# A change to a kernel

A Trainium2 kernel in Tile. Each change is traced through the code before it is run; then its result is given, and at the end why.

## The inputs

From the reference program:

~~~python
kernel_name = 'mk_xattn_ffn_d2_seqx_r4_0a30f8'
~~~

The reference program's inputs, by name, type and shape:

~~~text
x: float32 [16, 112, 256]
ctx_1024: float32 [16, 375, 256]
mask_BxS_bk1: bool [16, 112]
L0_xattn_Wq: float32 [256, 1024]
L0_xattn_Wk: float32 [256, 1024]
L0_xattn_Wv: float32 [256, 1024]
L0_xattn_Wo: float32 [1024, 256]
L0_xattn_bo: float32 [256]
L0_ffn_gate_w: float32 [2, 256]
L0_ffn_w1: float32 [2, 256, 1024]
L0_ffn_b1: float32 [2, 1024]
L0_ffn_w2: float32 [2, 1024, 256]
L0_ffn_b2: float32 [2, 256]
L0_ffn_sw1: float32 [256, 1024]
L0_ffn_sb1: float32 [1024]
L0_ffn_sw2: float32 [1024, 256]
L0_ffn_sb2: float32 [256]
L1_ffn_weight_int8: int8 [256, 256]
L1_ffn_weight_scale: float32 [256, 1]
L1_ffn_bias: float32 [256]
~~~

## The kernel

This version passes the check below.

~~~python
from contextlib import ExitStack
import concourse.bass as bass
import concourse.tile as tile
from concourse import bass_isa, mybir
from concourse._compat import with_exitstack
from concourse.masks import make_identity
F32 = mybir.dt.float32
I32 = mybir.dt.int32
BF16 = mybir.dt.bfloat16
I8 = mybir.dt.int8
U8 = mybir.dt.uint8
AF = mybir.ActivationFunctionType
ALU = mybir.AluOpType
AX = mybir.AxisListType
PSUM = bass.MemoryType.PSUM
P = 128
B, S, D = 16, 112, 256
SK = 375
KC, NKC = 125, 3
H, DH = 16, 64
INNER = H * DH
HID = 1024
DC = D // P
MC = INNER // P
FC = HID // P
GB = 2
NG = B // GB
GT = GB * S
EPS_LN = 1e-5
EPS_Q = 1e-5
NEG_BIG = 1e9
QSCALE = DH ** -0.5
ESCALE = D ** -0.5
ROUND = 1.5 * 2.0**23
UN = 4
UD = INNER // UN
WARM = 4
RSQRT_SEED = 0x5F3759DF
@with_exitstack
def tile_kernel(
    ctx: ExitStack,
    tc: tile.TileContext,
    x,
    ctx_in,
    mask_t,
    wq,
    wk,
    wv,
    wo,
    bo,
    gate_wt,
    w1,
    b1_t,
    w2,
    b2_t,
    sw1,
    sb1_t,
    sw2,
    sb2_t,
    wi8_t,
    wscale,
    bias,
    out,
):
    nc = tc.nc
    ctx.enter_context(tc.manual_schedule(engines={mybir.EngineType.PE}))
    wpool = ctx.enter_context(tc.tile_pool(name="weights", bufs=1))
    const = ctx.enter_context(tc.tile_pool(name="const", bufs=1))
    ctxp = ctx.enter_context(tc.tile_pool(name="ctx", bufs=6))
    tmp = ctx.enter_context(tc.tile_pool(name="tmp", bufs=2))
    small = ctx.enter_context(tc.tile_pool(name="small", bufs=4))
    first_att = ExitStack()
    awpool = first_att.enter_context(tc.tile_pool(name="att_weights", bufs=1))
    act = first_att.enter_context(tc.tile_pool(name="act", bufs=2))
    ps_sc = ctx.enter_context(tc.tile_pool(name="ps_sc", bufs=2, space=PSUM))
    ps_pp = ctx.enter_context(tc.tile_pool(name="ps_pp", bufs=1, space=PSUM))
    ps_pa = ctx.enter_context(tc.tile_pool(name="ps_pa", bufs=1, space=PSUM))
    ps_gen = ctx.enter_context(tc.tile_pool(name="ps_gen", bufs=2, space=PSUM))
    def gen(name):
        return ps_gen.tile([P, 512], F32, tag="gen", name=name)
    def turned(name):
        return ps_pp.tile([P, 512], F32, tag="pp", name=name)
    xall = const.tile([S, B, D], F32, tag="x", name="x")
    xs = [xall[:, b, :] for b in range(B)]
    ctx_nat = {}
    def load_ctx(b, again=False):
        t = ctxp.tile([KC, NKC, D], F32, tag="ctx_nat", name=f"ctx{b}_{int(again)}", bufs=3)
        nc.sync.dma_start(out=t, in_=ctx_in[b].rearrange("(c p) d -> p c d", p=KC))
        ctx_nat[b] = t
    def weight(src, name, dma, parts=1, pool=wpool):
        rows, cols = src.shape
        t = pool.tile([P, rows // P, cols], F32, tag=name, name=name)
        view = src.rearrange("(c p) n -> p c n", p=P)
        step = cols // parts
        for i in range(parts):
            sl = slice(i * step, (i + 1) * step)
            dma.dma_start(out=t[:, :, sl], in_=view[:, :, sl])
        return t
    t = ctxp.tile([KC, NKC, D], F32, tag="ctx_nat", name="ctx0_0", bufs=3)
    view = ctx_in[0].rearrange("(c p) d -> p c d", p=KC)
    nc.sync.dma_start(out=t[:S], in_=view[:S])
    nc.scalar.dma_start(out=xall[:, 0:2, :], in_=x[0:2].rearrange("b s d -> s b d"))
    nc.sync.dma_start(out=t[S:], in_=view[S:])
    ctx_nat[0] = t
    first_w = {
        n: awpool.tile([P, DC, INNER], F32, tag=n, name=n) for n in ("wk", "wq", "wv")
    }
    for k in range(UN):
        sl = slice(k * UD, (k + 1) * UD)
        for n, src, dma in (("wk", wk, nc.sync), ("wq", wq, nc.scalar), ("wv", wv, nc.sync)):
            dma.dma_start(
                out=first_w[n][:, :, sl], in_=src.rearrange("(c p) n -> p c n", p=P)[:, :, sl]
            )
        if k == 1:
            load_ctx(1)
    wk_sb, wq_sb, wv_sb = (first_w[n] for n in ("wk", "wq", "wv"))
    idle = tmp.tile([P, SK], F32, tag="e", name="idle", bufs=2)
    nc.vector.memset(idle, 0.0)
    pi = gen("pi")
    for _ in range(WARM):
        nc.tensor.matmul(pi[:, :SK], idle[:, :P], idle, start=True, stop=True)
    ident = const.tile([P, P], F32, tag="ident", name="ident")
    make_identity(nc, ident)
    ident16 = const.tile([P, P], BF16, tag="ident16", name="ident16")
    nc.vector.tensor_copy(ident16, ident)
    ones = const.tile([1, P], F32, tag="ones", name="ones")
    nc.vector.memset(ones, 1.0)
    def row_to_all(src, name):
        t = const.tile([S, D], F32, tag=name, name=name)
        nc.gpsimd.dma_start(out=t, in_=src.partition_broadcast(S))
        return t
    def small_const(src, name, dtype=F32):
        t = const.tile(list(src.shape), dtype, tag=name, name=name)
        nc.gpsimd.dma_start(out=t, in_=src)
        return t
    nc.sync.dma_start(out=xall[:, 2:4, :], in_=x[2:4].rearrange("b s d -> s b d"))
    bo_bc = row_to_all(bo, "bo")
    gw_sb = small_const(gate_wt, "gate")
    b1_sb = small_const(b1_t, "b1")
    sb1_sb = small_const(sb1_t, "sb1")
    b2_sb = small_const(b2_t, "b2")
    sb2_sb = small_const(sb2_t, "sb2")
    mask_sb = small_const(mask_t, "mask", I32)
    ws_bc = row_to_all(wscale, "wscale")
    bias_bc = row_to_all(bias, "bias")
    wi8_sb = tmp.tile([P, DC, D // 4], I32, tag="m1", name="wi8")
    nc.gpsimd.dma_start(out=wi8_sb, in_=wi8_t.rearrange("(c p) n -> p c n", p=P))
    wo_sb = weight(wo, "wo", nc.sync, 1, awpool)
    nc.sync.dma_start(out=xall[:, 4:, :], in_=x[4:].rearrange("b s d -> s b d"))
    sw1_sb = weight(sw1, "sw1", nc.sync)
    sw2_sb = weight(sw2, "sw2", nc.sync)
    w1_sb = [None, None]
    w2_sb = [None, None]
    for e in (1, 0):
        w1_sb[e] = weight(w1[e], f"w1_{e}", nc.sync)
        w2_sb[e] = weight(w2[e], f"w2_{e}", nc.sync)
    b2sum = const.tile([P, DC], F32, tag="b2sum", name="b2sum")
    nc.vector.tensor_tensor(b2sum, b2_sb[:, 0, :], b2_sb[:, 1, :], ALU.add)
    nc.vector.tensor_tensor(b2sum, b2sum, sb2_sb, ALU.add)
    negb = const.tile([S, B], F32, tag="negb", name="negb")
    nc.vector.tensor_scalar(negb, mask_sb.bitcast(U8), 1.0, NEG_BIG, ALU.subtract, ALU.mult)
    wi_sb = const.tile([P, DC, D], BF16, tag="wi", name="wi")
    nc.vector.tensor_copy(wi_sb, wi8_sb.bitcast(I8))
    def rsqrt(v, n, name):
        y = small.tile([S, n], F32, tag=f"rs_y{n}", name=f"y_{name}")
        t = small.tile([S, n], F32, tag=f"rs_t{n}", name=f"t_{name}")
        nc.vector.tensor_scalar(
            y.bitcast(I32), v.bitcast(I32), 1, None, ALU.logical_shift_right
        )
        nc.vector.tensor_scalar(
            y.bitcast(I32), y.bitcast(I32), -1.0, float(RSQRT_SEED), ALU.mult, ALU.add
        )
        for _ in range(3):
            nc.vector.tensor_tensor(t, y, y, ALU.mult)
            nc.vector.scalar_tensor_tensor(t, t, -0.5, v, ALU.mult, ALU.mult)
            nc.vector.scalar_tensor_tensor(y, t, 1.5, y, ALU.add, ALU.mult)
        return y
    def stats(bs, name):
        n = len(bs)
        mv = small.tile([S, n, 2], F32, tag=f"mv{n}", name=f"mv_{name}")
        for i, b in enumerate(bs):
            st = small.tile([S, 6], F32, tag="bn", name=f"bn_{name}_{i}")
            nc.vector.bn_stats(st, xs[b])
            nc.vector.bn_aggr(mv[:, i, :], st)
        v = small.tile([S, n], F32, tag=f"var{n}", name=f"var_{name}")
        nc.vector.tensor_scalar(v, mv[:, :, 1], EPS_LN, None, ALU.add)
        return mv, rsqrt(v, n, name)
    def normalize(b, mv, rstd, i, name):
        xn = tmp.tile([S, D], F32, tag="xn", name=f"xn_{name}_{b}", bufs=4)
        nc.vector.tensor_scalar(
            xn, xs[b], mv[:, i, 0:1], rstd[:, i : i + 1], ALU.subtract, ALU.mult
        )
        return xn
    def transposed(dst, src, name):
        pt = gen(f"pt_{name}")
        for c in range(DC):
            nc.tensor.transpose(
                pt[:, c * S : (c + 1) * S], src[:, c * P : (c + 1) * P], ident[:S, :S]
            )
        nc.scalar.copy(dst, pt[:, : DC * S].rearrange("p (c s) -> p c s", c=DC))
    ctxT, kT, vv, qT, xT0 = {}, {}, {}, {}, {}
    def ctxT_part(b, dc):
        if dc == 0:
            ctxT[b] = ctxp.tile([P, DC, SK], F32, tag="ctxT", name=f"ctxT{b}")
        pt = gen(f"pc_{b}_{dc}")
        for c in range(NKC):
            nc.tensor.transpose(
                pt[:, c * KC : (c + 1) * KC],
                ctx_nat[b][:, c, dc * P : (dc + 1) * P],
                ident[:KC, :KC],
            )
        nc.vector.tensor_copy(ctxT[b][:, dc, :], pt[:, :SK])
    def make_kT(b, m):
        pk = gen(f"pk_{b}_{m}")
        for dc in range(DC):
            nc.tensor.matmul(
                pk[:, :SK],
                wk_sb[:, dc, m * P : (m + 1) * P],
                ctxT[b][:, dc, :],
                start=(dc == 0),
                stop=(dc == DC - 1),
            )
        t = act.tile([P, SK], F32, tag="kT", name=f"kT_{b}_{m}", bufs=4)
        nc.scalar.copy(t, pk[:, :SK])
        kT[b, m] = t
    def make_v(b, k, cs):
        if cs[0] == 0:
            vv[b, k] = act.tile([KC, NKC, UD], F32, tag="v", name=f"v_{b}_{k}", bufs=2)
        pv = gen(f"pv_{b}_{k}_{cs[0]}")
        for n, c in enumerate(cs):
            for dc in range(DC):
                nc.tensor.matmul(
                    pv[:KC, n * UD : (n + 1) * UD],
                    ctxT[b][:, dc, c * KC : (c + 1) * KC],
                    wv_sb[:, dc, k * UD : (k + 1) * UD],
                    start=(dc == 0),
                    stop=(dc == DC - 1),
                )
        n = len(cs)
        nc.vector.tensor_copy(
            vv[b, k][:, cs[0] : cs[0] + n, :],
            pv[:KC, : n * UD].rearrange("p (c n) -> p c n", c=n),
        )
    norm0 = {}
    def q_norm(g):
        bs = range(g * GB, (g + 1) * GB)
        mv, rstd = stats(bs, f"l0_{g}")
        norm0[g] = [normalize(b, mv, rstd, i, "l0") for i, b in enumerate(bs)]
        for b in bs:
            nc.gpsimd.tensor_tensor(xs[b], xs[b], bo_bc, ALU.add)
    def q_turn(g, i):
        if i == 0:
            xT0[g] = act.tile([P, DC, GT], F32, tag="xT0", name=f"xT0_{g}", bufs=1)
        transposed(xT0[g][:, :, i * S : (i + 1) * S], norm0[g][i], f"x0_{g}_{i}")
    def make_q(g, m):
        pq = gen(f"pq_{g}_{m}")
        for dc in range(DC):
            nc.tensor.matmul(
                pq[:, :GT],
                wq_sb[:, dc, m * P : (m + 1) * P],
                xT0[g][:, dc, :],
                start=(dc == 0),
                stop=(dc == DC - 1),
            )
        t = act.tile([P, GT], F32, tag="qT", name=f"qT_{g}_{m}", bufs=MC + 2)
        if m % 2:
            nc.vector.tensor_scalar(t, pq[:, :GT], QSCALE, None, ALU.mult)
        else:
            nc.scalar.mul(t, pq[:, :GT], QSCALE)
        qT[g, m] = t
    probs, pTs, oT = {}, {}, {}
    def scores(u):
        b, k = divmod(u, UN)
        g, i = divmod(b, GB)
        tiles = []
        for j2 in range(2):
            m = 2 * k + j2
            sc = ps_sc.tile([P, 2, 512], F32, tag="sc", name=f"sc_{b}_{m}")
            for j in range(2):
                r = slice(j * DH, (j + 1) * DH)
                nc.tensor.matmul(
                    sc[:S, j, :SK],
                    qT[g, m][r, i * S : (i + 1) * S],
                    kT[b, m][r, :],
                    start=True,
                    stop=True,
                )
            tiles.append(sc)
        out_ps = []
        for j2, sc in enumerate(tiles):
            m = 2 * k + j2
            nmax = small.tile([S, 2], F32, tag="nmax", name=f"nmax_{b}_{m}")
            nc.vector.tensor_reduce(nmax, sc[:S, :, :SK], AX.X, ALU.max, negate=True)
            den = small.tile([S, 2], F32, tag="den", name=f"den_{b}_{m}")
            ps = []
            for j in range(2):
                p = act.tile([S, SK], F32, tag="p", name=f"p_{b}_{m}_{j}", bufs=6)
                nc.scalar.activation(
                    p, sc[:S, j, :SK], AF.Exp, bias=nmax[:, j : j + 1], accum_out=den[:, j : j + 1]
                )
                ps.append(p)
            rden = small.tile([S, 2], F32, tag="rden", name=f"rden_{b}_{m}")
            nc.vector.reciprocal(rden, den)
            for j in range(2):
                nc.gpsimd.tensor_scalar(ps[j], ps[j], rden[:, j : j + 1], None, ALU.mult)
            out_ps += ps
        probs[u] = out_ps
    def probs_T(p, name, on_act, pool, tag, bufs):
        pt = turned(f"pp_{name}")
        for c in range(NKC):
            nc.tensor.transpose(
                pt[:KC, c * S : (c + 1) * S], p[:, c * KC : (c + 1) * KC], ident[:S, :S]
            )
        t = pool.tile([KC, NKC * S], F32, tag=tag, name=f"pT_{name}", bufs=bufs)
        if on_act:
            nc.scalar.copy(t, pt[:KC, : NKC * S])
        else:
            nc.vector.tensor_copy(t, pt[:KC, : NKC * S])
        return t
    def unit_T(u, h):
        b, k = divmod(u, UN)
        pTs[u, h] = probs_T(probs[u][h], f"{b}_{k}_{h}", h % 2 == 0, act, "pT", 8)
    def weighted(u):
        b, k = divmod(u, UN)
        if k == 0:
            oT[b] = act.tile([P, MC, S], F32, tag="oT", name=f"oT_{b}")
        pa = ps_pa.tile([P, 512], F32, tag="pa", name=f"pa_{b}_{k}")
        for j2 in range(2):
            for c in range(NKC):
                for j in range(2):
                    h = 2 * j2 + j
                    nc.tensor.matmul(
                        pa[j * DH : (j + 1) * DH, j2 * S : (j2 + 1) * S],
                        vv[b, k][:, c, h * DH : (h + 1) * DH],
                        pTs[u, h][:, c * S : (c + 1) * S],
                        start=(c == 0),
                        stop=(c == NKC - 1),
                    )
        nc.vector.tensor_copy(
            oT[b][:, 2 * k : 2 * k + 2, :],
            pa[:, : 2 * S].rearrange("p (c s) -> p c s", c=2),
        )
    ffn_in, norm1 = {}, {}
    def attention_out(b):
        po = gen(f"po_{b}")
        for m in range(MC):
            nc.tensor.matmul(
                po[:S, :D], oT[b][:, m, :], wo_sb[:, m, :], start=(m == 0), stop=(m == MC - 1)
            )
        nc.vector.tensor_tensor(xs[b], po[:S, :D], xs[b], ALU.add)
        mv, rstd = stats([b], f"l1_{b}")
        norm1[b] = normalize(b, mv, rstd, 0, "l1")
    def ffn_turn(b):
        g, i = divmod(b, GB)
        if i == 0:
            ffn_in[g] = [
                tmp.tile([P, DC, GT], F32, tag=f"ffn_x{k}", name=f"ffn_x{k}_{g}") for k in range(2)
            ]
        xT, m1T = ffn_in[g]
        sl = slice(i * S, (i + 1) * S)
        xn = norm1[b]
        transposed(xT[:, :, sl], xn, f"x1_{b}")
    def gate(b):
        g, i = divmod(b, GB)
        xT, m1T = ffn_in[g]
        sl = slice(i * S, (i + 1) * S)
        xn = norm1[b]
        pg = gen(f"pg_{b}")
        for dc in range(DC):
            nc.tensor.matmul(
                pg[:S, :2], xT[:, dc, sl], gw_sb[:, dc, :], start=(dc == 0), stop=(dc == DC - 1)
            )
        gs = small.tile([S, 2], F32, tag="gs", name=f"gs_{b}")
        nc.vector.tensor_copy(gs, pg[:S, :2])
        second = small.tile([S, 1], F32, tag="second", name=f"second_{b}")
        nc.vector.tensor_tensor(second, gs[:, 1:2], gs[:, 0:1], ALU.is_gt)
        m1 = tmp.tile([S, D], F32, tag="m1", name=f"m1_{b}")
        nc.gpsimd.tensor_scalar(m1, xn, second, None, ALU.mult)
        norm1[b] = m1
    def ffn_turn_masked(b):
        g, i = divmod(b, GB)
        transposed(ffn_in[g][1][:, :, i * S : (i + 1) * S], norm1[b], f"m1_{b}")
    class Experts:
        def __init__(self, g):
            self.g, self.n, self.before = g, 0, None
            self.acc = None
            xT, m1T = ffn_in[g]
            self.steps = []
            for k, (src, wa, ba, wb) in enumerate(
                (
                    (xT, sw1_sb, sb1_sb, sw2_sb),
                    (m1T, w1_sb[1], b1_sb[:, 1, :], w2_sb[1]),
                    (xT, w1_sb[0], b1_sb[:, 0, :], w2_sb[0]),
                )
            ):
                self.steps += [(k, f, src, wa, ba, wb) for f in range(FC)]
        def second_layer(self, n, hT):
            _, f, _, _, _, wb = self.steps[n]
            for dc in range(DC):
                nc.tensor.matmul(
                    self.acc[:, dc, :GT],
                    wb[:, f, dc * P : (dc + 1) * P],
                    hT,
                    start=(n == 0),
                    stop=(n == len(self.steps) - 1),
                )
        def run(self, count):
            g = self.g
            if self.acc is None:
                self.acc = ps_sc.tile([P, 2, 512], F32, tag="sc", name=f"acc_{g}")
            for _ in range(count):
                n = self.n
                if n == len(self.steps):
                    return
                k, f, src, wa, ba, wb = self.steps[n]
                if k == 2 and f == 0:
                    xT, m1T = ffn_in[g]
                    nc.gpsimd.tensor_tensor(xT, xT, m1T, ALU.subtract)
                ph = gen(f"ph_{g}_{n}")
                for dc in range(DC):
                    nc.tensor.matmul(
                        ph[:, :GT],
                        wa[:, dc, f * P : (f + 1) * P],
                        src[:, dc, :],
                        start=(dc == 0),
                        stop=(dc == DC - 1),
                    )
                hT = tmp.tile([P, GT], F32, tag="hT", name=f"hT_{g}_{n}", bufs=3)
                if n % 2:
                    nc.vector.tensor_scalar(hT, ph[:, :GT], ba[:, f : f + 1], 0.0, ALU.add, ALU.max)
                else:
                    nc.scalar.activation(hT, ph[:, :GT], AF.Relu, bias=ba[:, f : f + 1])
                if self.before is not None:
                    self.second_layer(n - 1, self.before)
                self.before = hT
                self.n += 1
        def end(self):
            g = self.g
            self.second_layer(len(self.steps) - 1, self.before)
            yT = []
            for dc in range(DC):
                t = tmp.tile([P, GT], F32, tag="hT", name=f"yT_{g}_{dc}", bufs=3)
                nc.scalar.activation(t, self.acc[:, dc, :GT], AF.Identity, bias=b2sum[:, dc : dc + 1])
                yT.append(t)
            self.yT = yT
        def add(self):
            g, yT = self.g, self.yT
            for i in range(GB):
                b = g * GB + i
                py = gen(f"py_{b}")
                for dc in range(DC):
                    nc.tensor.transpose(
                        py[:S, dc * P : (dc + 1) * P], yT[dc][:, i * S : (i + 1) * S], ident
                    )
                nc.vector.tensor_tensor(xs[b], py[:S, :D], xs[b], ALU.add)
            mv, rstd = stats(range(g * GB, (g + 1) * GB), f"l2_{g}")
            for i in range(GB):
                norm2[g * GB + i] = normalize(g * GB + i, mv, rstd, i, "l2")
    norm2, xT2, es, rdens, aT = {}, {}, {}, {}, {}
    def second_1(b):
        xT2[b] = tmp.tile([P, DC, S], F32, tag="xT2", name=f"xT2_{b}")
        transposed(xT2[b], norm2[b], f"x2_{b}")
    def second_2(b):
        pe = gen(f"pe_{b}")
        for dc in range(DC):
            nc.tensor.matmul(
                pe[:S, :SK], xT2[b][:, dc, :], ctxT[b][:, dc, :], start=(dc == 0), stop=(dc == DC - 1)
            )
        e = tmp.tile([S, SK], F32, tag="e", name=f"e_{b}", bufs=2)
        nc.vector.tensor_scalar(e, pe[:S, :SK], ESCALE, negb[:, b : b + 1], ALU.mult, ALU.add)
        nmax = small.tile([S, 1], F32, tag="nmax2", name=f"nmax2_{b}")
        nc.vector.tensor_reduce(nmax, e, AX.X, ALU.max, negate=True)
        den = small.tile([S, 1], F32, tag="den2", name=f"den2_{b}")
        nc.scalar.activation(e, e, AF.Exp, bias=nmax, accum_out=den)
        rdens[b] = small.tile([S, 1], F32, tag="rden2", name=f"rden2_{b}")
        nc.vector.reciprocal(rdens[b], den)
        es[b] = e
    def second_3(b):
        aT[b] = probs_T(es[b], f"l2_{b}", b % 2 == 0, tmp, "aT", 2)
    def second_4(b):
        pa = gen(f"pa2_{b}")
        for c in range(NKC):
            nc.tensor.matmul(
                pa[:S, :D],
                aT[b][:, c * S : (c + 1) * S],
                ctx_nat[b][:, c, :],
                start=(c == 0),
                stop=(c == NKC - 1),
            )
        nc.vector.scalar_tensor_tensor(xs[b], pa[:S, :D], rdens[b], xs[b], ALU.mult, ALU.add)
    amax = const.tile([S, B], F32, tag="amax", name="amax")
    x3T = []
    def third(bs):
        mv, rstd = stats(bs, f"l3_{bs[0]}")
        for i, b in enumerate(bs):
            xn = normalize(b, mv, rstd, i, "l3")
            nc.vector.tensor_reduce(
                amax[:, b : b + 1], xn, AX.X, ALU.max, apply_absolute_value=True
            )
            nc.gpsimd.tensor_tensor(xs[b], xs[b], bias_bc, ALU.add)
            transposed(x3T[0][:, b, :, :], xn, f"x3_{b}")
    NU = B * UN
    extra = [[] for _ in range(NU + 8)]
    middle = [[] for _ in range(NU + 8)]
    def at(u, f, *a):
        extra[u].append((f, a))
    def mid(u, f, *a):
        middle[u].append((f, a))
    for b in range(B):
        u0 = b * UN
        if b + 1 < B:
            at(u0, ctxT_part, b + 1, 0)
            at(u0 + 1, ctxT_part, b + 1, 1)
        if b + 2 < B:
            at(u0 + 2, load_ctx, b + 2)
        at(u0 + UN + 1, attention_out, b)
        mid(u0 + UN + 2, ffn_turn, b)
        at(u0 + UN + 2, gate, b)
        mid(u0 + UN + 3, ffn_turn_masked, b)
    GU = GB * UN
    for g in range(NG - 1):
        at(g * GU, q_norm, g + 1)
        for i in range(GB):
            at(g * GU + 2 + i, q_turn, g + 1, i)
        for k in range(UN):
            for m in (2 * k, 2 * k + 1):
                at((g + 1) * GU - UN + k, make_q, g + 1, m)
    for k in range(1, UN):
        for m in (2 * k, 2 * k + 1):
            mid(k - 1, make_q, 0, m)
    experts = {}
    def block(g):
        experts[g] = Experts(g)
        experts[g].run(len(experts[g].steps))
        experts[g].end()
    def experts_add(g):
        experts[g].add()
    for g in range(NG - 2):
        u = (g + 1) * GU + UN - 1
        at(u, block, g)
        for i in range(GB):
            at(u, load_ctx, g * GB + i, True)
        mid(u + 1, experts_add, g)
        for i in range(GB):
            b = g * GB + i
            mid(u + 2 + i, second_1, b)
            at(u + 2 + i, second_2, b)
            mid(u + 3 + i, second_3, b)
            at(u + 3 + i, second_4, b)
    q_norm(0)
    for dc in range(DC):
        ctxT_part(0, dc)
    make_kT(0, 0)
    make_kT(0, 1)
    for i in range(GB):
        q_turn(0, i)
    for m in range(2):
        make_q(0, m)
    def unit(u, work=None):
        if u >= 2 and u - 2 < NU:
            weighted(u - 2)
        if u < NU:
            scores(u)
        nb, nk = divmod(u + 1, UN)
        vb, vk = divmod(u - 1, UN)
        has_k = u + 1 < NU
        has_p = 0 <= u - 1 < NU
        if has_p:
            unit_T(u - 1, 0)
        if has_k:
            make_kT(nb, 2 * nk)
        if has_p:
            unit_T(u - 1, 1)
            make_v(vb, vk, (0, 1))
        for f, a in middle[u]:
            f(*a)
        if work:
            work()
        if has_p:
            unit_T(u - 1, 2)
        if has_k:
            make_kT(nb, 2 * nk + 1)
        if has_p:
            unit_T(u - 1, 3)
            make_v(vb, vk, (2,))
        for f, a in extra[u]:
            f(*a)
    g6, g7 = NG - 2, NG - 1
    for i in range(GB):
        at(NU - 3, load_ctx, g6 * GB + i, True)
    for u in range(NU):
        unit(u)
    first = Experts(g6)
    for u in range(NU, NU + UN):
        unit(u, lambda: first.run(3))
        first.run(3)
    first.end()
    for i in range(GB):
        load_ctx(g7 * GB + i, True)
    first_att.close()
    fin = ctx.enter_context(tc.tile_pool(name="final", bufs=1))
    x3T.append(fin.tile([P, B, DC, S], F32, tag="x3T", name="x3T"))
    last = Experts(g7)
    b0 = g6 * GB
    early = list(range(0, B - 2 * GB))
    work = [
        lambda: third(early[0:4]),
        lambda: (third(early[4:8]), second_1(b0)),
        lambda: (second_2(b0), second_1(b0 + 1)),
        lambda: (second_2(b0 + 1), third(early[8:12])),
        lambda: (second_3(b0), second_3(b0 + 1)),
        lambda: (second_4(b0), second_4(b0 + 1)),
        lambda: third([b0, b0 + 1]),
    ]
    for n in range(8):
        last.run(3)
        if n == 0:
            first.add()
        if n < len(work):
            work[n]()
    last.end()
    last.add()
    b1 = g7 * GB
    for f in (second_1, second_2, second_3, second_4):
        for i in range(GB):
            f(b1 + i)
    third([b1, b1 + 1])
    amax1 = const.tile([S, 1], F32, tag="amax1", name="amax1")
    nc.vector.tensor_reduce(amax1, amax, AX.X, ALU.max)
    pm = gen("pm")
    nc.tensor.transpose(pm[:1, :S], amax1, ident[:S, :S])
    top = const.tile([1, 1], F32, tag="top", name="top")
    nc.vector.tensor_reduce(top, pm[:1, :S], AX.X, ALU.max)
    pb = gen("pb")
    nc.tensor.matmul(pb[:, :1], ones, top, start=True, stop=True)
    xscale = const.tile([P, 1], F32, tag="xscale", name="xscale")
    nc.vector.tensor_scalar(xscale, pb[:, :1], 1.0 / 127.0, EPS_Q, ALU.mult, ALU.max)
    rscale = const.tile([P, 1], F32, tag="rscale", name="rscale")
    nc.vector.reciprocal(rscale, xscale)
    wsx = fin.tile([S, 2, D], F32, tag="wsx", name="wsx")
    for j in range(2):
        nc.gpsimd.tensor_scalar(wsx[:, j, :], ws_bc, xscale[:S, :], None, ALU.mult)
    for pair in range(B // 2):
        t = x3T[0][:, 2 * pair : 2 * pair + 2, :, :]
        nc.vector.tensor_scalar(t, t, rscale, 127.0, ALU.mult, ALU.min)
        nc.vector.tensor_scalar(t, t, -128.0, ROUND, ALU.max, ALU.add)
        xi = fin.tile([P, 2, DC, S], BF16, tag="xi", name=f"xi_{pair}", bufs=3)
        nc.scalar.add(xi, t, -ROUND)
        pf = gen(f"pf_{pair}")
        for j in range(2):
            for c in range(DC):
                nc.tensor.matmul(
                    pf[:S, j * D : (j + 1) * D],
                    xi[:, j, c, :],
                    wi_sb[:, c, :],
                    start=(c == 0),
                    stop=(c == DC - 1),
                )
        y = fin.tile([S, 2, D], F32, tag="y", name=f"y_{pair}", bufs=3)
        nc.vector.tensor_tensor(
            y, pf[:S, : 2 * D].rearrange("p (j d) -> p j d", j=2), wsx, ALU.mult
        )
        nc.gpsimd.tensor_tensor(y, y, xall[:, 2 * pair : 2 * pair + 2, :], ALU.add)
        nc.sync.dma_start(
            out=out[2 * pair : 2 * pair + 2].rearrange("b s d -> s b d"), in_=y
        )
def kernel(**inputs):
    import numpy as np
    import concourse.bacc as bacc
    from concourse.bass_utils import run_bass_kernel_spmd
    def columns(a, lead):
        a = a.reshape(*lead, -1, P)
        return np.moveaxis(a, -1, 0)
    a = {k: np.asarray(v) for k, v in inputs.items()}
    laid = {
        "x": a["x"],
        "ctx": a["ctx_1024"],
        "mask_t": a["mask_BxS_bk1"].T,
        "wq": a["L0_xattn_Wq"],
        "wk": a["L0_xattn_Wk"],
        "wv": a["L0_xattn_Wv"],
        "wo": a["L0_xattn_Wo"],
        "bo": a["L0_xattn_bo"],
        "gate_wt": columns(a["L0_ffn_gate_w"], (2,)).transpose(0, 2, 1),
        "w1": a["L0_ffn_w1"],
        "b1_t": columns(a["L0_ffn_b1"], (2,)),
        "w2": a["L0_ffn_w2"],
        "b2_t": columns(a["L0_ffn_b2"], (2,)),
        "sw1": a["L0_ffn_sw1"],
        "sb1_t": columns(a["L0_ffn_sb1"], ()),
        "sw2": a["L0_ffn_sw2"],
        "sb2_t": columns(a["L0_ffn_sb2"], ()),
        "wi8_t": a["L1_ffn_weight_int8"].T,
        "wscale": a["L1_ffn_weight_scale"].reshape(-1),
        "bias": a["L1_ffn_bias"],
    }
    nc = bacc.Bacc("TRN2", target_bir_lowering=False, num_devices=1)
    arrays, args = {}, []
    for name, v in laid.items():
        v = np.ascontiguousarray(v)
        if v.dtype.itemsize == 1:
            v = v.view(np.int32)
        arrays[f"in_{name}"] = v
        args.append(
            nc.dram_tensor(f"in_{name}", v.shape, mybir.dt.from_np(v.dtype), kind="ExternalInput").ap()
        )
    out = nc.dram_tensor("out_0", (B, S, D), F32, kind="ExternalOutput").ap()
    with tile.TileContext(nc) as tc:
        tile_kernel(tc, *args, out)
    r = run_bass_kernel_spmd(nc, [arrays], core_ids=[0])
    return r.results[0]["out_0"]
~~~

## The check

Each version is built for the chip and then run in the instruction-level simulator with its race detector on. The run must end, and the outputs must be finite and agree with the reference within bounds. A version can fail by a data race, a semaphore race, a deadlock, NaN or inf, wrong values, a read of memory that it has not written, or a refusal by the build. The simulator fills memory that was never written with NaN and refuses most reads of bytes that still belong to an earlier tile. Tile gives a tile its slot at its first write; tiles of one tag take their slots in the order in which the code first writes them, while other ready work may be reordered; a deadlock over slots is found when the kernel is built. The race detector takes semaphore waits and drains, with what follows from them, as order. Queue order serves between TensorE's matmuls and transposes, except in the row-tile case below; on another engine it does not order a compute instruction's write after an earlier compute instruction's read, whatever the distance. It also counts as data races, when nothing orders them, two engines on one PSUM bank and 32-partition quadrant, reads included; two matmuls from different row tiles of one tiling mode into one bank and quadrant; and two Pool instructions in which different Q7 cores both read or both write the same 16 partitions, the cores being counted from each operand's start partition. A wait on an engine's compute instruction covers its earlier compute instructions. Most reads of SBUF or PSUM bytes last written under another tensor's name are refused, padding included.

## Change 1, to the kernel above

~~~diff
--- before.py
+++ after.py
@@ -63,7 +63,7 @@
     out,
 ):
     nc = tc.nc
-    ctx.enter_context(tc.manual_schedule(engines={mybir.EngineType.PE}))
+    ctx.enter_context(tc.manual_schedule())
     wpool = ctx.enter_context(tc.tile_pool(name="weights", bufs=1))
     const = ctx.enter_context(tc.tile_pool(name="const", bufs=1))
     ctxp = ctx.enter_context(tc.tile_pool(name="ctx", bufs=6))
@@ -98,10 +98,13 @@
         return t
     t = ctxp.tile([KC, NKC, D], F32, tag="ctx_nat", name="ctx0_0", bufs=3)
     view = ctx_in[0].rearrange("(c p) d -> p c d", p=KC)
-    nc.sync.dma_start(out=t[:S], in_=view[:S])
-    nc.scalar.dma_start(out=xall[:, 0:2, :], in_=x[0:2].rearrange("b s d -> s b d"))
+    nc.scalar.dma_start(out=t[:S], in_=view[:S])
+    nc.sync.dma_start(out=xall[:, 0:2, :], in_=x[0:2].rearrange("b s d -> s b d"))
     nc.sync.dma_start(out=t[S:], in_=view[S:])
     ctx_nat[0] = t
+    ones = const.tile([1, P], F32, tag="ones", name="ones")
+    nc.vector.memset(ones, 1.0)
+    nc.scalar.activation(ones[:, 0:1], ones[:, 1:2], AF.Identity)
     first_w = {
         n: awpool.tile([P, DC, INNER], F32, tag=n, name=n) for n in ("wk", "wq", "wv")
     }
@@ -114,6 +117,16 @@
         if k == 1:
             load_ctx(1)
     wk_sb, wq_sb, wv_sb = (first_w[n] for n in ("wk", "wq", "wv"))
+    nc.sync.dma_start(out=xall[:, 2:4, :], in_=x[2:4].rearrange("b s d -> s b d"))
+    wo_sb = weight(wo, "wo", nc.sync, 1, awpool)
+    nc.sync.dma_start(out=xall[:, 4:, :], in_=x[4:].rearrange("b s d -> s b d"))
+    sw1_sb = weight(sw1, "sw1", nc.sync)
+    sw2_sb = weight(sw2, "sw2", nc.sync)
+    w1_sb = [None, None]
+    w2_sb = [None, None]
+    for e in (1, 0):
+        w1_sb[e] = weight(w1[e], f"w1_{e}", nc.sync)
+        w2_sb[e] = weight(w2[e], f"w2_{e}", nc.sync)
     idle = tmp.tile([P, SK], F32, tag="e", name="idle", bufs=2)
     nc.vector.memset(idle, 0.0)
     pi = gen("pi")
@@ -121,10 +134,6 @@
         nc.tensor.matmul(pi[:, :SK], idle[:, :P], idle, start=True, stop=True)
     ident = const.tile([P, P], F32, tag="ident", name="ident")
     make_identity(nc, ident)
-    ident16 = const.tile([P, P], BF16, tag="ident16", name="ident16")
-    nc.vector.tensor_copy(ident16, ident)
-    ones = const.tile([1, P], F32, tag="ones", name="ones")
-    nc.vector.memset(ones, 1.0)
     def row_to_all(src, name):
         t = const.tile([S, D], F32, tag=name, name=name)
         nc.gpsimd.dma_start(out=t, in_=src.partition_broadcast(S))
@@ -133,7 +142,6 @@
         t = const.tile(list(src.shape), dtype, tag=name, name=name)
         nc.gpsimd.dma_start(out=t, in_=src)
         return t
-    nc.sync.dma_start(out=xall[:, 2:4, :], in_=x[2:4].rearrange("b s d -> s b d"))
     bo_bc = row_to_all(bo, "bo")
     gw_sb = small_const(gate_wt, "gate")
     b1_sb = small_const(b1_t, "b1")
@@ -145,22 +153,14 @@
     bias_bc = row_to_all(bias, "bias")
     wi8_sb = tmp.tile([P, DC, D // 4], I32, tag="m1", name="wi8")
     nc.gpsimd.dma_start(out=wi8_sb, in_=wi8_t.rearrange("(c p) n -> p c n", p=P))
-    wo_sb = weight(wo, "wo", nc.sync, 1, awpool)
-    nc.sync.dma_start(out=xall[:, 4:, :], in_=x[4:].rearrange("b s d -> s b d"))
-    sw1_sb = weight(sw1, "sw1", nc.sync)
-    sw2_sb = weight(sw2, "sw2", nc.sync)
-    w1_sb = [None, None]
-    w2_sb = [None, None]
-    for e in (1, 0):
-        w1_sb[e] = weight(w1[e], f"w1_{e}", nc.sync)
-        w2_sb[e] = weight(w2[e], f"w2_{e}", nc.sync)
     b2sum = const.tile([P, DC], F32, tag="b2sum", name="b2sum")
-    nc.vector.tensor_tensor(b2sum, b2_sb[:, 0, :], b2_sb[:, 1, :], ALU.add)
-    nc.vector.tensor_tensor(b2sum, b2sum, sb2_sb, ALU.add)
     negb = const.tile([S, B], F32, tag="negb", name="negb")
-    nc.vector.tensor_scalar(negb, mask_sb.bitcast(U8), 1.0, NEG_BIG, ALU.subtract, ALU.mult)
     wi_sb = const.tile([P, DC, D], BF16, tag="wi", name="wi")
-    nc.vector.tensor_copy(wi_sb, wi8_sb.bitcast(I8))
+    def late_constants():
+        nc.vector.tensor_tensor(b2sum, b2_sb[:, 0, :], b2_sb[:, 1, :], ALU.add)
+        nc.vector.tensor_tensor(b2sum, b2sum, sb2_sb, ALU.add)
+        nc.vector.tensor_scalar(negb, mask_sb.bitcast(U8), 1.0, NEG_BIG, ALU.subtract, ALU.mult)
+        nc.vector.tensor_copy(wi_sb, wi8_sb.bitcast(I8))
     def rsqrt(v, n, name):
         y = small.tile([S, n], F32, tag=f"rs_y{n}", name=f"y_{name}")
         t = small.tile([S, n], F32, tag=f"rs_t{n}", name=f"t_{name}")
@@ -170,9 +170,14 @@
         nc.vector.tensor_scalar(
             y.bitcast(I32), y.bitcast(I32), -1.0, float(RSQRT_SEED), ALU.mult, ALU.add
         )
+        w = small.tile([S, n], F32, tag=f"rs_w{n}", name=f"w_{name}")
+        nc.vector.tensor_scalar(w, v, -0.5, None, ALU.mult)
         for _ in range(3):
-            nc.vector.tensor_tensor(t, y, y, ALU.mult)
-            nc.vector.scalar_tensor_tensor(t, t, -0.5, v, ALU.mult, ALU.mult)
+            if n == 1:
+                nc.vector.scalar_tensor_tensor(t, y, w, y, ALU.mult, ALU.mult)
+            else:
+                nc.vector.tensor_tensor(t, y, y, ALU.mult)
+                nc.vector.tensor_tensor(t, t, w, ALU.mult)
             nc.vector.scalar_tensor_tensor(y, t, 1.5, y, ALU.add, ALU.mult)
         return y
     def stats(bs, name):
@@ -209,7 +214,10 @@
                 ctx_nat[b][:, c, dc * P : (dc + 1) * P],
                 ident[:KC, :KC],
             )
-        nc.vector.tensor_copy(ctxT[b][:, dc, :], pt[:, :SK])
+        if b == 0:
+            nc.scalar.copy(ctxT[b][:, dc, :], pt[:, :SK])
+        else:
+            nc.vector.tensor_copy(ctxT[b][:, dc, :], pt[:, :SK])
     def make_kT(b, m):
         pk = gen(f"pk_{b}_{m}")
         for dc in range(DC):
@@ -269,10 +277,10 @@
             nc.scalar.mul(t, pq[:, :GT], QSCALE)
         qT[g, m] = t
     probs, pTs, oT = {}, {}, {}
+    soft = {}
     def scores(u):
         b, k = divmod(u, UN)
         g, i = divmod(b, GB)
-        tiles = []
         for j2 in range(2):
             m = 2 * k + j2
             sc = ps_sc.tile([P, 2, 512], F32, tag="sc", name=f"sc_{b}_{m}")
@@ -285,26 +293,27 @@
                     start=True,
                     stop=True,
                 )
-            tiles.append(sc)
-        out_ps = []
-        for j2, sc in enumerate(tiles):
-            m = 2 * k + j2
             nmax = small.tile([S, 2], F32, tag="nmax", name=f"nmax_{b}_{m}")
             nc.vector.tensor_reduce(nmax, sc[:S, :, :SK], AX.X, ALU.max, negate=True)
-            den = small.tile([S, 2], F32, tag="den", name=f"den_{b}_{m}")
-            ps = []
-            for j in range(2):
-                p = act.tile([S, SK], F32, tag="p", name=f"p_{b}_{m}_{j}", bufs=6)
-                nc.scalar.activation(
-                    p, sc[:S, j, :SK], AF.Exp, bias=nmax[:, j : j + 1], accum_out=den[:, j : j + 1]
-                )
-                ps.append(p)
-            rden = small.tile([S, 2], F32, tag="rden", name=f"rden_{b}_{m}")
-            nc.vector.reciprocal(rden, den)
-            for j in range(2):
-                nc.gpsimd.tensor_scalar(ps[j], ps[j], rden[:, j : j + 1], None, ALU.mult)
-            out_ps += ps
-        probs[u] = out_ps
+            soft[u, j2] = (sc, nmax)
+        probs[u] = []
+    def exps(u, j2):
+        sc, nmax = soft.pop((u, j2))
+        den = small.tile([S, 2], F32, tag="den", name=f"den_{u}_{j2}")
+        for j in range(2):
+            p = act.tile([S, SK], F32, tag="p", name=f"p_{u}_{j2}_{j}", bufs=8)
+            nc.scalar.activation(
+                p, sc[:S, j, :SK], AF.Exp, bias=nmax[:, j : j + 1], accum_out=den[:, j : j + 1]
+            )
+            probs[u].append(p)
+        soft[u, j2] = den
+    def divide(u, j2):
+        den = soft.pop((u, j2))
+        rden = small.tile([S, 2], F32, tag="rden", name=f"rden_{u}_{j2}")
+        nc.vector.reciprocal(rden, den)
+        for j in range(2):
+            p = probs[u][2 * j2 + j]
+            nc.gpsimd.tensor_scalar(p, p, rden[:, j : j + 1], None, ALU.mult)
     def probs_T(p, name, on_act, pool, tag, bufs):
         pt = turned(f"pp_{name}")
         for c in range(NKC):
@@ -319,7 +328,7 @@
         return t
     def unit_T(u, h):
         b, k = divmod(u, UN)
-        pTs[u, h] = probs_T(probs[u][h], f"{b}_{k}_{h}", h % 2 == 0, act, "pT", 8)
+        pTs[u, h] = probs_T(probs[u][h], f"{b}_{k}_{h}", h >= 2, act, "pT", 8)
     def weighted(u):
         b, k = divmod(u, UN)
         if k == 0:
@@ -439,7 +448,7 @@
             self.second_layer(len(self.steps) - 1, self.before)
             yT = []
             for dc in range(DC):
-                t = tmp.tile([P, GT], F32, tag="hT", name=f"yT_{g}_{dc}", bufs=3)
+                t = tmp.tile([P, GT], F32, tag="yT", name=f"yT_{g}_{dc}")
                 nc.scalar.activation(t, self.acc[:, dc, :GT], AF.Identity, bias=b2sum[:, dc : dc + 1])
                 yT.append(t)
             self.yT = yT
@@ -472,8 +481,7 @@
         nc.vector.tensor_reduce(nmax, e, AX.X, ALU.max, negate=True)
         den = small.tile([S, 1], F32, tag="den2", name=f"den2_{b}")
         nc.scalar.activation(e, e, AF.Exp, bias=nmax, accum_out=den)
-        rdens[b] = small.tile([S, 1], F32, tag="rden2", name=f"rden2_{b}")
-        nc.vector.reciprocal(rdens[b], den)
+        rdens[b] = den
         es[b] = e
     def second_3(b):
         aT[b] = probs_T(es[b], f"l2_{b}", b % 2 == 0, tmp, "aT", 2)
@@ -487,18 +495,23 @@
                 start=(c == 0),
                 stop=(c == NKC - 1),
             )
-        nc.vector.scalar_tensor_tensor(xs[b], pa[:S, :D], rdens[b], xs[b], ALU.mult, ALU.add)
+        rden = small.tile([S, 1], F32, tag="rden2", name=f"rden2_{b}")
+        nc.vector.reciprocal(rden, rdens[b])
+        nc.vector.scalar_tensor_tensor(xs[b], pa[:S, :D], rden, xs[b], ALU.mult, ALU.add)
     amax = const.tile([S, B], F32, tag="amax", name="amax")
     x3T = []
     def third(bs):
         mv, rstd = stats(bs, f"l3_{bs[0]}")
+        rows = [normalize(b, mv, rstd, i, "l3") for i, b in enumerate(bs[:2])]
         for i, b in enumerate(bs):
-            xn = normalize(b, mv, rstd, i, "l3")
+            xn = rows[i]
+            transposed(x3T[0][:, b, :, :], xn, f"x3_{b}")
             nc.vector.tensor_reduce(
                 amax[:, b : b + 1], xn, AX.X, ALU.max, apply_absolute_value=True
             )
             nc.gpsimd.tensor_tensor(xs[b], xs[b], bias_bc, ALU.add)
-            transposed(x3T[0][:, b, :, :], xn, f"x3_{b}")
+            if i + 2 < len(bs):
+                rows.append(normalize(bs[i + 2], mv, rstd, i + 2, "l3"))
     NU = B * UN
     extra = [[] for _ in range(NU + 8)]
     middle = [[] for _ in range(NU + 8)]
@@ -519,15 +532,16 @@
         mid(u0 + UN + 3, ffn_turn_masked, b)
     GU = GB * UN
     for g in range(NG - 1):
-        at(g * GU, q_norm, g + 1)
+        at(g * GU + 2, q_norm, g + 1)
         for i in range(GB):
-            at(g * GU + 2 + i, q_turn, g + 1, i)
+            mid(g * GU + 4, q_turn, g + 1, i)
         for k in range(UN):
             for m in (2 * k, 2 * k + 1):
                 at((g + 1) * GU - UN + k, make_q, g + 1, m)
     for k in range(1, UN):
         for m in (2 * k, 2 * k + 1):
             mid(k - 1, make_q, 0, m)
+    at(1, late_constants)
     experts = {}
     def block(g):
         experts[g] = Experts(g)
@@ -556,35 +570,49 @@
         q_turn(0, i)
     for m in range(2):
         make_q(0, m)
+    blocks = {(g + 1) * GU + UN - 1 for g in range(NG - 2)}
     def unit(u, work=None):
-        if u >= 2 and u - 2 < NU:
-            weighted(u - 2)
-        if u < NU:
-            scores(u)
         nb, nk = divmod(u + 1, UN)
         vb, vk = divmod(u - 1, UN)
+        has_s = u < NU
         has_k = u + 1 < NU
         has_p = 0 <= u - 1 < NU
-        if has_p:
-            unit_T(u - 1, 0)
+        has_w = u >= 2 and u - 2 < NU
+        after_block = u - 1 in blocks
+        if has_w and after_block:
+            weighted(u - 2)
+        if has_s:
+            scores(u)
+            exps(u, 0)
+            exps(u, 1)
+        if has_w and not after_block:
+            weighted(u - 2)
         if has_k:
             make_kT(nb, 2 * nk)
         if has_p:
+            unit_T(u - 1, 0)
+        if has_s:
+            divide(u, 0)
+        if has_p:
+            make_v(vb, vk, (0, 1))
             unit_T(u - 1, 1)
-            make_v(vb, vk, (0, 1))
+        if has_s:
+            divide(u, 1)
         for f, a in middle[u]:
             f(*a)
         if work:
             work()
-        if has_p:
-            unit_T(u - 1, 2)
         if has_k:
             make_kT(nb, 2 * nk + 1)
         if has_p:
+            unit_T(u - 1, 2)
+            make_v(vb, vk, (2,))
+        if has_p and u in blocks:
             unit_T(u - 1, 3)
-            make_v(vb, vk, (2,))
         for f, a in extra[u]:
             f(*a)
+        if has_p and u not in blocks:
+            unit_T(u - 1, 3)
     g6, g7 = NG - 2, NG - 1
     for i in range(GB):
         at(NU - 3, load_ctx, g6 * GB + i, True)
@@ -640,7 +668,8 @@
     wsx = fin.tile([S, 2, D], F32, tag="wsx", name="wsx")
     for j in range(2):
         nc.gpsimd.tensor_scalar(wsx[:, j, :], ws_bc, xscale[:S, :], None, ALU.mult)
-    for pair in range(B // 2):
+    pfs = {}
+    def quantized(pair):
         t = x3T[0][:, 2 * pair : 2 * pair + 2, :, :]
         nc.vector.tensor_scalar(t, t, rscale, 127.0, ALU.mult, ALU.min)
         nc.vector.tensor_scalar(t, t, -128.0, ROUND, ALU.max, ALU.add)
@@ -656,14 +685,21 @@
                     start=(c == 0),
                     stop=(c == DC - 1),
                 )
+        pfs[pair] = pf
+    def stored(pair):
         y = fin.tile([S, 2, D], F32, tag="y", name=f"y_{pair}", bufs=3)
         nc.vector.tensor_tensor(
-            y, pf[:S, : 2 * D].rearrange("p (j d) -> p j d", j=2), wsx, ALU.mult
+            y, pfs[pair][:S, : 2 * D].rearrange("p (j d) -> p j d", j=2), wsx, ALU.mult
         )
         nc.gpsimd.tensor_tensor(y, y, xall[:, 2 * pair : 2 * pair + 2, :], ALU.add)
         nc.sync.dma_start(
             out=out[2 * pair : 2 * pair + 2].rearrange("b s d -> s b d"), in_=y
         )
+    for pair in range(B // 2 + 1):
+        if pair < B // 2:
+            quantized(pair)
+        if pair > 0:
+            stored(pair - 1)
 def kernel(**inputs):
     import numpy as np
     import concourse.bacc as bacc
~~~

### Trace

1. Hunks in order:
 - `manual_schedule()` now covers every engine.
 - ctx0's first DMA and x[0:2] swap queues. `ones` moves up and gains a ScalarE Identity on columns 0 and 1.
 - Weight and x loads on SP move earlier in the code. `ident16` is removed.
 - b2sum, negb and wi are computed in `late_constants`, queued at unit 1.
 - `rsqrt` gains tag `rs_w{n}`, and n==1 uses a pointer scalar.
 - ctxT for b=0 is evacuated by ScalarE.
 - `scores` splits into scores/exps/divide. Tag `p` goes from 6 to 8 bufs.
 - unit_T changes its evacuation engine. `yT` gets its own tag (2 bufs).
 - `rdens` holds den, and the reciprocal moves to second_4.
 - `third` normalizes two rows ahead.
 - q_norm moves to 8g+2; q_turn moves to mid 8g+4.
 - `unit` is reordered. The output loop is skewed by one pair.

2. Space, since `p`, `yT` and `rs_w` grow. Bytes per partition, each tile padded to 32:
 - weights 6×8192 = 49152; att_weights 4×8192 = 32768.
 - const: x 16384, ident 512, ones 512, three rows 3072, wi 1024, and small ones 512: 22016.
 - ctx: 3×3072 + 6×3008 = 27264.
 - tmp: e 3008, m1 2048, xn 4096, ffn_x 7168, hT 2688, yT 1792, xT2 1792, aT 2688: 25280.
 - small: 24 tags×4×32 = 3072.
 - act: kT 6016, v 6144, xT0 1792, qT 8960, p 12032, pT 10752, oT 7168: 52864.

 The sum is 212416. The Trainium skill gives 224 KiB less 16 KiB of descriptor scratch, about 208 KiB, or about 212,800. That leaves about 400 bytes: it fits, narrowly. The old total was 207488. `final` opens only after `first_att.close()`, so it does not add to this.

3. With every engine in code order, does any tile need a slot whose last reader comes later in the code? If none does, executing in code order is always possible. Steps 4 to 7 run the tags.

4. Attention tags.
 - `p`: `exps(u,0)`, `exps(u,1)` take 4 while unit u-1's 4 are live. u-2's last read is `unit_T(u-2,3)` at the end of unit u-1, before or after extras. 8 slots suffice.
 - `pT`: 4 of u-2 are read by `weighted(u-2)` before `unit_T(u-1,0)`; 8 is enough.
 - `v`: weighted(u-2) precedes make_v(u-1), 2 slots.
 - `kT`: scores(u) precedes make_kT(u+1), 4 slots.
 - `sc`: scores(11) takes both, exps(11) releases them, block(0)'s `acc` takes one, `end()` reads it, and scores(12) follows.
 - `pp` and `pa` are evacuated on the spot.
 - `den`, `nmax`: two per unit with 4 slots; every `soft.pop` follows its store.

5. xn (4 slots) with the moved q_norm, mod 8.
 - Unit 2 extras: gate (last reader of norm1) is registered before q_norm; q_norm takes two.
 - Unit 4 mid: `mid(g * GU + 4, q_turn...)` is registered before experts_add, so two are read out and then norm2 takes two.
 - Unit 5: second_1 releases one in mid, then attention_out takes one.
 - Never above 4.
 - xT0 has one buffer. Its next write at 8g+4 follows make_q for group g, ending at 8g-1 (unit 2 for g=0). The new make_q reads come in extras of 8g+4, after both halves are turned.

6. Tail. In work[0], first.add holds two xn and third takes two. After `transposed` and the reduce of row 0, `rows.append` takes its slot. work[1] behaves the same before second_1(b0), so there is no overrun. The skewed output has pf pair and pair-1 live in `gen` (2); stored(pair-1) precedes quantized(pair+1). The last trip, pair=8, only stores 7. yT's two tiles are read by add before the next end().

7. ctx_nat (3 slots). At units 10 and 11, loads 4, 0 again and 1 again find the slots of 1, 2 and 3 already read (last at unit 9). Load 5 at unit 14 takes 4's slot, last read at 13. After the unit loop, 12 and 13 again are held, 14 again takes the third slot, and 15 again waits for `second_4(b0)` in work[5], which is later code. Is that a cycle? Only SP is held. The next SP work is the output stores, while second_4(12) needs 12's load (unit 61), aT and PE work, none behind the waiting load. It closes by dependence, provided order is kept per engine, as the earlier `engines={...}` argument indicates.

8. Moved writes and reads.
 - b2sum is written at unit 1, first read by block(0).end at 11. negb is read at 13; wi at the end.
 - wi8 holds an m1 slot until unit 1, while gate(0) first writes m1 at 6.
 - ones: memset writes all 128 columns before the activation; input column 1 and output column 0 are disjoint, and Identity gives 1.0. The matmul still sees ones.
 - ctx0: partitions 0–111 and 112–124 are both loaded.

9. Arithmetic. `scalar_tensor_tensor(t, y, w, y, MULT, MULT)` gives y·w·y with w = -0.5v, and w is [S,1] fp32: a legal pointer scalar. For n of 2 and 4, y·y·w elementwise is equal. The reciprocal of den before the product is the same value. `third` takes amax from the same xn.

10. Banks. nmax reads both sc banks on VectorE, and ACT's exps need nmax, so the two are ordered. The two score matmuls of a pair sit on row halves 0 and 64 and write separate banks `sc[:S, j]`. pa groups finish before the next `start` in their quadrants. evacuation-engine swaps leave one reader per bank. Tile supplies the semaphores, with no critical section in the code. GpSimd touches only SBUF, with operands starting at partition 0.

11. Weighing: no certain fault emerges. Residual risks are the margin of about 400 bytes and the SP load in step 7. The riskiest new access is the four extra live `p` tiles, closed by `bufs=8`. The forecast is that the version will pass.

Verdict before the run: it passes the check (chance of passing: 83 in 100).

### Result

The version passed the check. It also gave the right result on a Trainium2 chip.

## Why change 1 passed

A near version deadlocked:

~~~text
DeadlockException: Deadlock detected!
Tile ctx15_1_9147 (needed by I-9148, InstDMACopy from kernel.py::88) is waiting for a slot of tag 'ctx_nat' of pool 'ctx' (bufs=3); all of that tag's slots are held by ctx12_1_8667, ctx13_1_8669, ctx14_1_9145.
Tile xn_l3_2_9245 (needed by I-9246, InstTensorScalarPtr from kernel.py::195) is waiting for a slot of tag 'xn' of pool 'tmp' (bufs=4); all of that tag's slots are held by xn_l2_12_9207, xn_l2_13_9209, xn_l3_0_9241, xn_l3_1_9243.
If the tiles on a line above must be live at the same time, raise bufs= for their tag or give some of them another tag.
  line 742, in kernel: with tile.TileContext(nc) as tc:
~~~

From that version to this one:

~~~diff
--- before.py
+++ after.py
@@ -503,6 +503,7 @@
     def third(bs):
         mv, rstd = stats(bs, f"l3_{bs[0]}")
-        rows = [normalize(b, mv, rstd, i, "l3") for i, b in enumerate(bs)]
-        for b, xn in zip(bs, rows):
+        rows = [normalize(b, mv, rstd, i, "l3") for i, b in enumerate(bs[:2])]
+        for i, b in enumerate(bs):
+            xn = rows[i]
             transposed(x3T[0][:, b, :, :], xn, f"x3_{b}")
             nc.vector.tensor_reduce(
@@ -510,4 +511,6 @@
             )
             nc.gpsimd.tensor_tensor(xs[b], xs[b], bias_bc, ALU.add)
+            if i + 2 < len(bs):
+                rows.append(normalize(bs[i + 2], mv, rstd, i + 2, "l3"))
     NU = B * UN
     extra = [[] for _ in range(NU + 8)]
@@ -582,10 +585,9 @@
             scores(u)
             exps(u, 0)
+            exps(u, 1)
         if has_w and not after_block:
             weighted(u - 2)
         if has_k:
             make_kT(nb, 2 * nk)
-        if has_s:
-            exps(u, 1)
         if has_p:
             unit_T(u - 1, 0)
~~~

The tightest place is `third(early[0:4])` in `work[0]`. `first.add()` has just written two `xn` tiles for batches 12 and 13. They are read only by `second_1(b0)` in `work[1]` and `second_1(b0 + 1)` in `work[2]`. With `bufs=4`, two slots remain for `third`.

The line `for i, b in enumerate(bs[:2])` takes exactly those two. Each further row is normalized by `rows.append(...)` only after `transposed` and the `tensor_reduce` of row i have been issued, so row i's slot can come free first.

The near version normalized all four rows up front. Its message shows this: `xn_l3_2` waits while `xn_l2_12`, `xn_l2_13`, `xn_l3_0` and `xn_l3_1` hold all four slots. Releasing `xn_l3_0` needs its `tensor_reduce`, which comes later on the same VectorE stream, held in code order by `manual_schedule()`. Releasing the l2 tiles needs the transposes of `second_1`, which stand on TensorE behind the transposes of `xn_l3_2`, the tile that waits.

The `ctx15_1` line is likely a consequence: its slot waits for `second_4(b0)` in `work[5]`, which was never reached. The passing version has that wait too, and it resolves. The diff also moves `exps(u, 1)` from after `make_kT` to directly after `exps(u, 0)`; it touches neither tag in the message.

The deciding rule is in the code, with the message naming the held slots: tiles needed at once must fit `bufs`, counting those whose reader comes later on the engine that waits, or on another engine behind work that needs the waiting tile.

The trace in hindsight. The forecast was right. Step 6 decided it: two `xn` held by `first.add()`, two taken by `third`, and the append after the row's last reads. Step 7 also foresaw the batch 15 load waiting on `second_4(b0)`; the message's three holders, 12, 13 and 14, match its count.

Step 11 has "the four extra live `p` tiles": the tag goes from 6 to 8 buffers, which is two more slots. It also ranks `p` above `xn`, the tag that broke the near version.

The space sum recounts to 212416, with about 400 bytes spare, and the pass settles that doubt. Step 7's view that order is kept per engine was inferred from the old `engines={...}` argument; the pass agrees with it.

To carry over. When a change puts every engine in code order, count at each first write the live tiles of its tag, including those left by an earlier stage. Check that a slot's last reader is not issued later on the engine that waits for it, nor on another engine behind work that needs the waiting tile.
